# A change to a kernel

A Trainium2 kernel in raw Bass for eight cores. Each change is traced through the code before it is run; then its result is given, and at the end why.

## The inputs

From the reference program:

~~~python
kernel_name = 'mk_seq_postln_d1_jaxref_1024_7f197d'
~~~

The reference program's inputs, by name, type and shape, before any split over the cores:

~~~text
L0_attn_x: float32 [8, 2048, 1024]
L0_attn_W_qkv: float32 [3072, 1024]
L0_attn_b_qkv: float32 [3072]
L0_attn_W_gate: float32 [1024, 1024]
L0_attn_b_gate: float32 [1024]
L0_ffn_wqkv: float32 [2, 1024, 1536]
L0_ffn_q_scale: float32 [2, 64]
L0_ffn_k_scale: float32 [2, 64]
L0_ffn_wo: float32 [2, 512, 1024]
L0_ffn_ln_g: float32 [2, 1024]
L0_ffn_ln_b: float32 [2, 1024]
L0_ffn_w1: float32 [2, 1024, 5460]
L0_ffn_b1: float32 [2, 5460]
L0_ffn_w2: float32 [2, 2730, 1024]
L0_ffn_b2: float32 [2, 1024]
~~~

## The kernel

This version passes the check below. Parts that the changes do not touch are left out, as marked.

~~~python
import numpy as np
import ml_dtypes
from contextlib import ExitStack
import concourse.bass as bass
import concourse.mybir as mybir
from concourse.alu_op_type import AluOpType as OP
from concourse.bass_utils import run_bass_kernel_spmd
F32 = mybir.dt.float32
BF16 = mybir.dt.bfloat16
FP16 = mybir.dt.float16
AX = mybir.AxisListType
AF = mybir.ActivationFunctionType
BB = ml_dtypes.bfloat16
T, D, DJ = 2048, 1024, 8
NB, BT = 4, 512
XW = 16 + BT
HEADS, DH, INNER = 8, 64, 512
WIN = 512
HID = 2730
NPC = 22
TAIL = HID - 21 * 128
QK_SCALE = 8.0
NSTEP = 8
NSLOT = 5
NLOAD = 19
C_K, C_V, C_G, C_Q = 0, 8, 16, 24
C_L, C_LW = 32, 70
O_B1A, O_B1G, O_B2, O_LG, O_LB, O_KS, O_QS = 0, 22, 44, 52, 60, 68, 69
N_VEC = C_L + 2 * C_LW
SEM_NAMES = (
    "const_in", "x_in0", "x_in1", "x_in2", "x_in3", "wqkv_in", "wo_in", "tab_in",
    "slot_in0", "slot_in1", "slot_in2", "slot_in3", "slot_in4", "prep",
    "filled",
    "k_sb", "kv", "cum", "carry", "t1", "g_lin", "g_exp", "g_ln", "gate", "gated", "s_sum",
    "l_sq", "l_m2", "l_var", "l_ln", "l_rs", "l_mr", "l_mul", "l_ap", "hn", "halo",
    "x1_st0", "x1_st1", "x1_st2", "x1_st3",
    "z_sq", "ss_ln", "rn", "zn", "rot_a", "rot_b", "roped", "v_sb",
    "s_min", "p_exp", "den", "p_norm", "pt_in0", "pt_in1", "o_sb", "x2",
    "gelu", "hg", "x3",
    "x1_ld", "y_add", "out_st0", "out_st1", "out_st2", "out_st3",
) + tuple(f"wa_in{m}" for m in range(8))
def weave(main, side, lo=0.0, hi=1.0):
    out, n, k = [], len(main), 0
    for i, p in enumerate(main):
        out.append(p)
        f = ((i + 1) / n - lo) / (hi - lo)
        upto = len(side) if i == n - 1 else max(0, min(len(side), int(round(f * len(side)))))
        out += side[k:upto]
        k = max(k, upto)
    return out
def a0_pieces(b):
    return [("a0", b, m, x) for m in range(DJ) for x in "KVGQ"]
def ln_stats(kind, i):
    return [("lst", kind, i, j) for j in range(DJ)] + [("lch", kind, i)]
def qkv_pieces(n):
    out = []
    for c in range(DJ + 3):
        if c < DJ:
            out.append(("qk", n, c))
        if 1 <= c <= DJ:
            out.append(("ss", n, c - 1))
        if c >= 3:
            out.append(("ro", n, c - 3))
        if 2 <= c <= DJ + 1:
            out.append(("zn", n, c - 2))
        if c % 2 == 1 and c < DJ:
            out.append(("v", n, c // 2))
    return out
def attn_pieces(n):
    out = []
    for u in range(16 + 3):
        if u < 16:
            out.append(("sc", n, u))
        if 1 <= u <= 16:
            out.append(("nm", n, u - 1))
        if u >= 3:
            out.append(("av", n, u - 3))
            if (u - 3) % 4 == 3:
                out.append(("ot", n, (u - 3) // 4))
    return out
def w1_pieces(n):
    return [("w1", n, c, x) for c in range(NPC - 1) for x in "ga"] + [("w1", n, NPC - 1, "t")]
def w2_pieces(n):
    return [("w2", n, dc, h) for dc in range(DJ) for h in range(2)]
def build_order():
    o = []
    lap = [[("lap", b, jp) for jp in range(4)] for b in range(NB)]
    wo = [[("wo", n, m) for m in range(DJ)] for n in range(NSTEP)]
    hn = [[("hn", n, h) for h in range(2)] for n in range(NSTEP)]
    o += a0_pieces(0) + ln_stats("A", 0)
    o += weave(a0_pieces(1), lap[0] + qkv_pieces(0)) + ln_stats("A", 1)
    o += weave(a0_pieces(2), lap[1] + attn_pieces(0) + wo[0] + qkv_pieces(1)) + ln_stats("A", 2)
    o += weave(a0_pieces(3), lap[2] + attn_pieces(1)) + ln_stats("A", 3)
    o += lap[3] + ln_stats("F", 0) + hn[0]
    for n in range(NSTEP):
        l, b = n // NB, n % NB
        side = [("hal", n)]
        if n + 1 < NSTEP:
            side += wo[n + 1]
        if l == 1 and b > 0:
            side += fin_pieces(b - 1)
        o += weave(w1_pieces(n), side, 0.0, 0.5)
        if n + 1 < NSTEP:
            o += ln_stats("F", n + 1)
        if n + 2 < NSTEP:
            q = qkv_pieces(n + 2)
            o += q[:3] + [hn[n + 1][0]] + q[3:8] + [hn[n + 1][1]] + q[8:]
            o += weave(w2_pieces(n), attn_pieces(n + 2))
        else:
            o += weave(w2_pieces(n), hn[n + 1] if n + 1 < NSTEP else [])
    o += fin_pieces(NB - 1)
    return o
def fin_pieces(b):
    return [("yadd", b, h) for h in range(2)] + ln_stats("Y", b) + [("yap", b, j) for j in range(DJ)]
class Prog:
    def __init__(self, nc):
        self.nc = nc
        self.st = ExitStack()
        self.order = build_order()
        self._number()
        self._declare_dram()
        self._alloc()
        self.S = {n: self.st.enter_context(nc.semaphore(n)) for n in SEM_NAMES}
    def _number(self):
        self.F, self.RB, self.SQ = {}, {}, {}
        self.LQ, self.LAP, self.HC, self.NAP = {}, {}, {}, {}
        filled = ring = sq = lq = ap = halo = 0
        for p in self.order:
            k = p[0]
            if k in ("a0", "v", "wo", "w1") or (k == "w2" and p[3] == 0):
                self.RB[p[:3] if k == "w2" else p] = ring % 3
                ring += 1
            if k in ("a0", "lst", "qk", "ss", "zn", "v", "sc", "av", "wo", "w1") \
                    or (k == "w2" and p[3] == 1):
                filled += 1
                self.F[p] = filled
            if k in ("lst", "qk"):
                self.SQ[p] = sq % 4
                sq += 1
            if k == "lch":
                self.LQ[p[1:]] = lq
                self.LAP[p[1:]] = ap
                lq += 1
            if k in ("lap", "hn", "yap"):
                ap += 1
                self.NAP[p] = ap
            if k == "lap" and p[2] == 3 and p[1] < NB - 1:
                halo += 1
                self.HC["x1", p[1] + 1] = halo
            if k == "hal":
                n, b = p[1], p[1] % NB
                if b < NB - 1:
                    halo += 1
                    self.HC["x2", n + 1] = halo
                if 1 <= n < NB:
                    halo += 1
                    self.HC["x3", n] = halo
        for p in self.order:
            if p[0] == "lst":
                self.LQ[p[1:3]] = self.LQ[p[1], p[2]]
    def _declare_dram(self):
        nc = self.nc
        def inp(name, shape, dt=F32):
            return nc.dram_tensor(name, shape, dt, kind="ExternalInput").ap()
        self.dx = inp("xT", [NB, 128, DJ * BT])
        self.dwa = inp("wa", [8, 128, 4096])
        self.dwqkv = inp("wqkv_i", [2, 128, 12288])
        self.dwo = inp("wo_i", [2, 128, 4096])
        self.dw1 = inp("w1_i", [2, 11, 128, 4096])
        self.dw2 = inp("w2_i", [2, DJ, 128, NPC * 128])
        self.dvec = inp("vecs", [128, N_VEC])
        self.dtab = inp("rope", [NB, 128, 4 * BT], FP16)
        self.dmask = inp("mask", [128, 256], BF16)
        self.deye = inp("eye", [128, 128], BF16)
        self.dones = inp("onem", [128, 128], BF16)
        self.dbd = inp("bd", [128, 128], BF16)
        self.dsw = inp("sw", [128, 128], FP16)
        self.dout = nc.dram_tensor("outT", [D, T], F32, kind="ExternalOutput").ap()
        self.dx1 = nc.dram_tensor("x1h", [NB, 128, DJ * BT], BF16, kind="Internal").ap()
    def sb(self, name, cols, dtype=BF16):
        return self.st.enter_context(self.nc.sbuf_tensor(name, [128, cols], dtype))
    def _alloc(self):
        self.XT = self.sb("XT", DJ * NB * XW)
# ... lines 184 to 191 left out
        self.SQB = self.sb("SQB", 4 * BT)
# ... lines 193 to 196 left out
        self.P = self.sb("P", 2 * 1280)
        self.PT = self.sb("PT", 2 * 1280)
# ... lines 199 to 221 left out
        self.ONEM = self.sb("ONEM", 128)
        self.BD = self.sb("BD", 128)
        self.EYE = self.sb("EYE", 128)
        self.SW = self.sb("SW", 128, FP16)
        ps = self.st.enter_context(self.nc.psum_tensor("pR", [128, 3 * 512], F32))
        self.pS = self.st.enter_context(self.nc.psum_tensor("pS", [128, 2048], F32))
        self.pO = self.st.enter_context(self.nc.psum_tensor("pO", [128, 512], F32))
        self.ring = [ps[:, 512 * k:512 * (k + 1)] for k in range(3)]
        self.XTv = self.XT[:].rearrange("p (j b n) -> p j b n", j=DJ, b=NB)
    def x(self, j, b, shift=0):
        o = (j * NB + b) * XW + 16 - shift
        return self.XT[:, o:o + BT]
    def xs(self, j, b):
        return self.x(j, b, 1 if j >= 4 else 0)
    def xj(self, j0, j1, b, shift=0):
        return self.XTv[:, j0:j1, b, 16 - shift:XW - shift]
    def slot(self, i):
        return self.WA[:, 4096 * (i % NSLOT):4096 * (i % NSLOT + 1)]
    def hg(self, c):
        o = 4096 * NSLOT + 512 * c
        return self.WA[:, o:o + 512]
    def sbank(self, k):
        return self.pS[:, 512 * k:512 * (k + 1)]
    def vec(self, l, o):
        c = C_L + C_LW * l + o
        return self.VEC[:, c:c + 1]
    def kt(self, g, slot, lo, hi):
        o = (g * 2 + slot) * BT
        return self.KT[:, o + lo:o + hi]
    def lsrc(self, kind, i, j):
        if kind == "A":
            return self.SB[:, BT * j:BT * (j + 1)]
        if kind == "F":
            return self.xs(j, i % NB)
        return self.x(j, i)
    @staticmethod
    def window(n, t):
        return (4 - t if n % NB else 0), t + 1
    def pe(self, e):
        S, F = self.S, self.F
        free = [None, None, None]
        n_sc = n_zn = n_ss = n_ro = n_ln = n_ot = 0
        e.wait_ge(S["const_in"], 96)
        for p in self.order:
            k = p[0]
            if p in self.RB:
                r = self.RB[p]
                if free[r]:
                    e.wait_ge(S[free[r][0]], free[r][1])
                bank = self.ring[r]
            if k == "a0":
                _, b, m, x = p
                i = 8 * b + m
                if m == 0 and x == "K":
                    e.wait_ge(S[f"x_in{b}"], 16)
                if b == 0 and x == "K":
                    e.wait_ge(S[f"wa_in{m}"], 16)
                w0 = 4096 * m + 1024 * "KVGQ".index(x)
                for j in range(DJ):
                    ins = e.matmul(bank, self.WA[:, w0 + 128 * j:w0 + 128 * (j + 1)], self.x(j, b),
                                   start=(j == 0), stop=(j == DJ - 1))
                ins.then_inc(S["filled"], 1)
                free[r] = ({"K": "k_sb", "V": "kv", "G": "g_lin", "Q": "t1"}[x], i + 1)
            elif k == "lst":
                _, kind, i, j = p
                q = self.LQ[kind, i]
                if j == 0:
                    if n_sc:
                        e.wait_ge(S["p_exp"], 2 * n_sc)
                    if n_zn:
                        e.wait_ge(S["zn"], n_zn)
                        e.wait_ge(S["ss_ln"], n_ss)
                    if q:
                        e.wait_ge(S["l_mr"], q)
                e.wait_ge(S["l_sq"], 8 * q + j + 1)
                sq = self.SQB[:, BT * self.SQ[p]:BT * (self.SQ[p] + 1)]
                e.matmul(self.sbank(2), self.ONEM[:], self.lsrc(kind, i, j),
                         start=(j == 0), stop=(j == DJ - 1))
                e.matmul(self.sbank(3), self.ONEM[:], sq,
                         start=(j == 0), stop=(j == DJ - 1)).then_inc(S["filled"], 1)
                n_ln = q + 1
            elif k == "qk":
                _, n, c = p
                l, b = n // NB, n % NB
                if c == 0:
                    if l == 0:
                        e.wait_ge(S["l_ap"], self.NAP["lap", b, 3])
                        e.wait_ge(S["wqkv_in"], 48)
                        e.wait_ge(S["prep"], 6)
                        if b:
                            e.wait_ge(S["halo"], self.HC["x1", b])
                    else:
                        e.wait_ge(S["x3"], 8 * (b + 1))
                        e.wait_ge(S["wqkv_in"], 96)
                        if b:
                            e.wait_ge(S["halo"], self.HC["x3", b])
                    if n_sc:
                        e.wait_ge(S["p_exp"], 2 * n_sc)
                if c == 2 and n_ln:
                    e.wait_ge(S["l_mr"], n_ln)
                if c >= 3:
                    e.wait_ge(S["zn"], 8 * n + c - 2)
                elif n:
                    e.wait_ge(S["zn"], 8 * n)
                for j in range(DJ):
                    o = 1024 * c + 128 * j
                    ins = e.matmul(self.sbank(c % 3), self.WQKV[:, o:o + 128], self.xs(j, b),
                                   start=(j == 0), stop=(j == DJ - 1))
                ins.then_inc(S["filled"], 1)
            elif k == "ss":
                _, n, c = p
# ... lines 333 to 338 left out
                q = self.SQ["qk", n, c]
                e.matmul(self.sbank(3), self.BD[:], self.SQB[:, BT * q:BT * (q + 1)],
                         start=True, stop=True).then_inc(S["filled"], 1)
                n_ss += 1
            elif k == "ro":
                n_ro += 1
            elif k == "zn":
                _, n, c = p
                e.wait_ge(S["zn"], 8 * n + c + 1)
                if n_ro:
                    e.wait_ge(S["rot_b"], n_ro)
                if c == 0 and n_ot:
                    e.wait_ge(S["o_sb"], n_ot)
                e.matmul(self.pO[:], self.SW[:], self.ZN[:],
                         start=True, stop=True).then_inc(S["filled"], 1)
                n_zn += 1
            elif k == "v":
                _, n, t = p
                b = n % NB
                for j in range(DJ):
                    ins = e.matmul(bank, self.xs(j, b)[:, 128 * t:128 * (t + 1)],
                                   self.WQKV[:, 8192 + 512 * j:8192 + 512 * (j + 1)],
                                   start=(j == 0), stop=(j == DJ - 1))
                ins.then_inc(S["filled"], 1)
                free[r] = ("v_sb", 4 * n + t + 1)
            elif k == "sc":
# ... lines 365 to 368 left out
                if u == 0:
                    e.wait_ge(S["zn"], 8 * n + 8)
                    e.wait_ge(S["ss_ln"], 8 * n + 8)
                if n_ln:
                    e.wait_ge(S["l_mr"], n_ln)
                if n_sc:
                    e.wait_ge(S["p_exp"], 2 * n_sc)
                before, own = self.window(n, t)
                last = before + own - 1
# ... lines 378 to 388 left out
                for i, (kslot, lo, hi, o) in enumerate(parts):
                    ends = i == len(parts) - 1 or parts[i + 1][3] // 512 > o // 512
                    for hd in range(2):
                        h = slice(64 * hd, 64 * hd + 64)
                        ins = e.matmul(self.pS[:, 1024 * hd + o:1024 * hd + o + hi - lo],
                                       self.QT[h, BT * g + 128 * t:BT * g + 128 * (t + 1)],
                                       self.kt(g, kslot, lo, hi)[h, :], start=False, stop=ends)
                ins.then_inc(S["filled"], 1)
                n_sc += 1
            elif k == "av":
                _, n, u = p
                g, t = u // 4, u % 4
                U = 16 * n + u
                e.wait_ge(S["v_sb"], 4 * n + t + 1)
                if t == 0:
                    if n_ot:
                        e.wait_ge(S["o_sb"], n_ot)
                    e.wait_ge(S["rot_b"], n_ro)
                e.wait_ge(S[f"pt_in{U % 2}"], 16 * (U // 2 + 1))
                before, own = self.window(n, t)
                nch = before + own
                for kc in range(nch):
                    vt = 4 * (1 - n % 2) + t + kc if kc < before else 4 * (n % 2) + kc - before
                    for hd in range(2):
                        o = 1280 * (U % 2) + 128 * (nch * hd + kc)
                        ins = e.matmul(self.pO[64 * hd:64 * hd + 64, 128 * t:128 * (t + 1)],
                                       self.V[:, BT * vt + 64 * (2 * g + hd):
                                              BT * vt + 64 * (2 * g + hd + 1)],
                                       self.PT[:, o:o + 128], start=(kc == 0), stop=(kc == nch - 1))
                ins.then_inc(S["filled"], 1)
            elif k == "ot":
                n_ot += 1
            elif k == "wo":
                _, n, m = p
                if m == 0:
                    e.wait_ge(S["o_sb"], 4 * n + 4)
                    e.wait_ge(S["wo_in"], 16 * (n // NB + 1))
                for g in range(4):
                    ins = e.matmul(bank, self.WO[:, 1024 * g + 128 * m:1024 * g + 128 * (m + 1)],
                                   self.OT[:, BT * g:BT * (g + 1)], start=(g == 0), stop=(g == 3))
                ins.then_inc(S["filled"], 1)
                free[r] = ("x2", 8 * n + m + 1)
            elif k == "w1":
# ... lines 432 to 437 left out
                for j in range(DJ):
                    if c == 0 and x == "g":
                        e.wait_ge(S["hn"], 8 * n + j + 1)
                    ins = e.matmul(bank[0:wd, :],
                                   self.slot(i)[:, w0 + 128 * j:w0 + 128 * j + wd],
                                   self.HN[:, BT * j:BT * (j + 1)],
                                   start=(j == 0), stop=(j == DJ - 1))
                ins.then_inc(S["filled"], 1)
                free[r] = ("gelu" if x == "g" else "hg", NPC * n + c + 1)
            elif k == "w2":
                _, n, dc, h = p
                i = NLOAD * n + 11 + dc
                r = self.RB[p[:3]]
                bank = self.ring[r]
                if h == 0:
                    if free[r]:
                        e.wait_ge(S[free[r][0]], free[r][1])
                    e.wait_ge(S[f"slot_in{i % NSLOT}"], 16 * (i // NSLOT + 1))
                for pc in range(11 * h, 11 * h + 11):
                    if dc == 0:
                        e.wait_ge(S["hg"], NPC * n + pc + 1)
                    kk = 128 if pc < NPC - 1 else TAIL
                    ins = e.matmul(bank, self.slot(i)[0:kk, 128 * pc:128 * (pc + 1)],
                                   self.hg(pc)[0:kk, :], start=(pc == 0), stop=(pc == NPC - 1))
                if h == 1:
                    ins.then_inc(S["filled"], 1)
                    free[r] = ("x3", 8 * n + dc + 1)
    def act(self, e):
        S, F = self.S, self.F
        sq_user = [0, 0, 0, 0]
        e.wait_ge(S["const_in"], 96)
        e.wait_ge(S["prep"], 6)
        for p in self.order:
# ... lines 471 to 488 left out
                e.wait_ge(S["g_exp"], i + 1)
                e.activation(self.E, self.E, AF.Ln, bias=self.CST[:, 1:2]).then_inc(S["g_ln"], 1)
                e.wait_ge(S["g_ln"], i + 1)
                if i:
                    e.wait_ge(S["gated"], i)
                e.activation(self.GS, self.E, AF.Exp, scale=-1.0).then_inc(S["gate"], 1)
            elif k == "lst":
                _, kind, i, j = p
                q = self.LQ[kind, i]
                if kind == "A":
                    e.wait_ge(S["s_sum"], 8 * i + j + 1)
                elif kind == "F":
                    e.wait_ge(S["x2"], 8 * i + j + 1)
                    if j == 4 and i % NB:
                        e.wait_ge(S["halo"], self.HC["x2", i])
                else:
                    e.wait_ge(S["y_add"], 2 * i + j // 4 + 1)
                s = self.SQ[p]
                if sq_user[s]:
                    e.wait_ge(S["filled"], sq_user[s])
                e.activation(self.SQB[:, BT * s:BT * (s + 1)], self.lsrc(kind, i, j),
                             AF.Square).then_inc(S["l_sq"], 1)
                sq_user[s] = F[p]
            elif k == "lch":
                _, kind, i = p
                q = self.LQ[kind, i]
                e.wait_ge(S["filled"], F["lst", kind, i, DJ - 1])
                if q:
                    e.wait_ge(S["l_rs"], q)
                e.activation(self.V1[:], self.sbank(2), AF.Square).then_inc(S["l_m2"], 1)
                e.wait_ge(S["l_var"], q + 1)
                e.activation(self.V1[:], self.V1[:], AF.Ln).then_inc(S["l_ln"], 1)
                e.wait_ge(S["l_ln"], q + 1)
                if self.LAP[kind, i]:
                    e.wait_ge(S["l_ap"], self.LAP[kind, i])
                e.activation(self.RH[:] if kind == "F" else self.R[:], self.V1[:], AF.Exp,
                             scale=-0.5).then_inc(S["l_rs"], 1)
            elif k == "qk":
# ... lines 527 to 529 left out
                if sq_user[s]:
                    e.wait_ge(S["filled"], sq_user[s])
                e.activation(self.SQB[:, BT * s:BT * (s + 1)], self.sbank(c % 3),
                             AF.Square).then_inc(S["z_sq"], 1)
                sq_user[s] = F["ss", n, c]
            elif k == "ss":
# ... lines 536 to 539 left out
                if m >= 2:
                    e.wait_ge(S["zn"], m - 1)
                e.activation(rn, self.sbank(3), AF.Ln, bias=self.CST[:, 2:3]).then_inc(S["ss_ln"], 1)
                e.wait_ge(S["ss_ln"], m + 1)
                e.activation(rn, rn, AF.Exp, scale=-0.5).then_inc(S["rn"], 1)
            elif k == "v":
# ... lines 546 to 548 left out
                e.copy(self.V[:, BT * vt:BT * (vt + 1)],
                       self.ring[self.RB[p]]).then_inc(S["v_sb"], 1)
            elif k == "sc":
                _, n, u = p
                U = 16 * n + u
                w = 128 * sum(self.window(n, u % 4))
                for hd in range(2):
                    cc = 2 * (U % 2) + hd
                    e.wait_ge(S["s_min"], 2 * U + hd + 1)
                    if hd == 0 and U >= 2:
                        e.wait_ge(S[f"pt_in{U % 2}"], 16 * (U // 2))
                    e.activation(self.P[:, 1280 * (U % 2) + w * hd:1280 * (U % 2) + w * (hd + 1)],
                                 self.pS[:, 1024 * hd:1024 * hd + w], AF.Exp,
                                 bias=self.NM[:, cc:cc + 1], scale=-1.0,
                                 accum_out=self.DEN[:, cc:cc + 1]).then_inc(S["p_exp"], 1)
            elif k == "ot":
                _, n, g = p
                e.wait_ge(S["filled"], F["av", n, 4 * g + 3])
                e.copy(self.OT[:, BT * g:BT * (g + 1)], self.pO[:]).then_inc(S["o_sb"], 1)
            elif k == "w1" and p[3] != "a":
                _, n, c, x = p
                m = NPC * n + c
# ... lines 571 to 580 left out
    def dve(self, e):
        S, F = self.S, self.F
        halo = 0
# ... lines 584 to 594 left out
        for p in self.order:
# ... lines 596 to 670 left out
            elif k == "hn":
# ... lines 672 to 680 left out
                if h and b:
                    e.wait_ge(S["halo"], self.HC["x2", n])
                e.tensor_tensor(half, self.xj(4 * h, 4 * h + 4, b, h),
                                self.RH[:].unsqueeze(1).broadcast_to((128, 4, BT)),
# ... lines 685 to 690 left out
                for j in range(4 * h, 4 * h + 4):
                    hj = self.HN[:, BT * j:BT * (j + 1)]
                    e.tensor_scalar(hj, hj, self.vec(l, O_LG + j), self.vec(l, O_LB + j),
                                    op0=OP.mult, op1=OP.add).then_inc(S["hn"], 1)
            elif k == "zn":
                _, n, c = p
# ... lines 697 to 701 left out
                e.scalar_tensor_tensor(self.ZN[:], self.sbank(c % 3), scale,
                                       self.RN[:, BT * (c % 2):BT * (c % 2 + 1)],
                                       op0=OP.mult, op1=OP.mult).then_inc(S["zn"], 1)
                e.wait_ge(S["zn"], m + 1)
                if c == 0:
                    e.wait_ge(S["tab_in"], 16 * (n + 1))
                o = BT * (2 if c % 2 == 0 else 0)
                e.tensor_tensor(self.RA[:], self.ZN[:], self.TAB[:, o:o + BT],
                                op=OP.mult).then_inc(S["rot_a"], 1)
            elif k == "ro":
                _, n, c = p
                m = 8 * n + c
                g = c // 2
                o = BT * (3 if c % 2 == 0 else 1)
                e.wait_ge(S["filled"], F["zn", n, c])
                if m:
                    e.wait_ge(S["roped"], m)
                e.tensor_tensor(self.RBT[:], self.pO[:], self.TAB[:, o:o + BT],
                                op=OP.mult).then_inc(S["rot_b"], 1)
                e.wait_ge(S["rot_a"], m + 1)
                e.wait_ge(S["rot_b"], m + 1)
                dst = self.kt(g, n % 2, 0, BT) if c % 2 == 0 else self.QT[:, BT * g:BT * (g + 1)]
                e.tensor_tensor(dst, self.RA[:], self.RBT[:], op=OP.add).then_inc(S["roped"], 1)
            elif k == "sc":
                _, n, u = p
                U = 16 * n + u
                w = 128 * sum(self.window(n, u % 4))
                for hd in range(2):
# ... lines 730 to 732 left out
                    if hd == 0 and U >= 2:
                        e.wait_ge(S["p_exp"], 2 * U - 2)
                    e.tensor_reduce(self.NM[:, cc:cc + 1], self.pS[:, 1024 * hd:1024 * hd + w],
                                    axis=AX.X, op=OP.min).then_inc(S["s_min"], 1)
            elif k == "nm":
                _, n, u = p
                U = 16 * n + u
                w = 128 * sum(self.window(n, u % 4))
                e.wait_ge(S["p_exp"], 2 * U + 2)
                if U:
                    e.wait_ge(S["p_norm"], 2 * U)
                e.reciprocal(self.RC[:], self.DEN[:, 2 * (U % 2):2 * (U % 2) + 2]
                             ).then_inc(S["den"], 1)
                e.wait_ge(S["den"], U + 1)
                for hd in range(2):
                    o = 1280 * (U % 2) + w * hd
                    e.tensor_scalar(self.P[:, o:o + w], self.P[:, o:o + w], self.RC[:, hd:hd + 1],
                                    None, op0=OP.mult).then_inc(S["p_norm"], 1)
            elif k == "wo":
                _, n, m = p
                l, b = n // NB, n % NB
                e.wait_ge(S["filled"], F[p])
                if m == 0:
                    if l == 0:
                        e.wait_ge(S["l_ap"], self.NAP["lap", b, 3])
                        e.wait_ge(S[f"x1_st{b}"], 16)
                        if b < NB - 1:
                            e.wait_ge(S["halo"], self.HC["x1", b + 1])
                    else:
                        e.wait_ge(S["x3"], 8 * (b + 1))
                        if b < NB - 1:
                            e.wait_ge(S["halo"], self.HC["x3", b + 1])
                e.tensor_tensor(self.x(m, b), self.ring[self.RB[p]], self.x(m, b),
                                op=OP.add).then_inc(S["x2"], 1)
            elif k == "hal":
                _, n = p
                b = n % NB
                e.wait_ge(S["halo"], halo)
                if b < NB - 1:
                    e.wait_ge(S["filled"], max(F["qk", n + 1, 7], F["v", n + 1, 3]))
                    e.wait_ge(S["x2"], 8 * n + 8)
                    e.tensor_copy(self.XTv[:, 4:8, b + 1, 15:16],
                                  self.XTv[:, 4:8, b, XW - 1:XW]).then_inc(S["halo"], 1)
                    halo += 1
                if 1 <= n < NB:
                    e.wait_ge(S["l_ap"], self.NAP["hn", n, 1])
                    e.wait_ge(S["x3"], 8 * n)
                    e.tensor_copy(self.XTv[:, 4:8, n, 15:16],
                                  self.XTv[:, 4:8, n - 1, XW - 1:XW]).then_inc(S["halo"], 1)
                    halo += 1
            elif k == "w1" and p[3] != "g":
# ... lines 784 to 787 left out
                e.wait_ge(S["filled"], F[p])
                e.wait_ge(S["gelu"], m + 1)
                e.scalar_tensor_tensor(self.hg(c)[0:wd, :], self.ring[self.RB[p]][0:wd, :],
                                       self.vec(n // NB, O_B1A + c)[0:wd, :],
                                       self.GT[0:wd, g0:g0 + BT],
                                       op0=OP.add, op1=OP.mult).then_inc(S["hg"], 1)
            elif k == "w2" and p[3] == 1:
                _, n, dc, _ = p
                b = n % NB
                e.wait_ge(S["filled"], F[p])
                if dc == 0:
                    e.wait_ge(S["x2"], 8 * n + 8)
                    if b < NB - 1:
                        e.wait_ge(S["halo"], self.HC["x2", n + 1])
                xt = self.x(dc, b)
                e.scalar_tensor_tensor(xt, self.ring[self.RB[p[:3]]], self.vec(n // NB, O_B2 + dc), xt,
# ... lines 804 to 826 left out
    def pool(self, e):
        S, F = self.S, self.F
        def x_load(b):
            e.dma_start(out=self.xj(0, DJ, b),
                        in_=self.dx[b].rearrange("p (j n) -> p j n", j=DJ)).then_inc(S[f"x_in{b}"], 16)
        def wqkv_load(l):
            for c in range(3):
                e.dma_start(out=self.WQKV[:, 4096 * c:4096 * (c + 1)],
                            in_=self.dwqkv[l][:, 4096 * c:4096 * (c + 1)]).then_inc(S["wqkv_in"], 16)
        def slot_load(i):
            n, q = i // NLOAD, i % NLOAD
            l, sem = n // NB, S[f"slot_in{i % NSLOT}"]
            if q < 11:
                w = 4096 if q < 10 else 3072
                e.dma_start(out=self.slot(i)[:, 0:w], in_=self.dw1[l, q][:, 0:w]).then_inc(sem, 16)
            else:
                e.dma_start(out=self.slot(i)[:, 0:128 * NPC],
                            in_=self.dw2[l, q - 11]).then_inc(sem, 16)
# ... lines 845 to 853 left out
        for p in self.order:
# ... lines 855 to 857 left out
                slot_load(p[2])
            elif k == "w1" and ((p[2] % 2 == 1 and p[3] == "a") or p[3] == "t"):
                e.wait_ge(S["filled"], F[p])
                i = NLOAD * p[1] + p[2] // 2 + NSLOT
                if i < NLOAD * NSTEP:
                    slot_load(i)
            elif k == "w2" and p[3] == 1:
                if p[1] == 2 and p[2] == 0:
                    e.wait_ge(S["filled"], F["wo", 3, 7])
                    e.dma_start(out=self.WO[:], in_=self.dwo[1]).then_inc(S["wo_in"], 16)
                e.wait_ge(S["filled"], F[p])
                i = NLOAD * p[1] + 11 + p[2] + NSLOT
                if i < NLOAD * NSTEP:
                    slot_load(i)
            elif k == "sc" and p[1] == 3 and p[2] == 0:
                e.wait_ge(S["filled"], max(F["qk", 3, 7], F["v", 3, 3]))
                wqkv_load(1)
    def sp(self, e):
        S = self.S
        def x1_load(b):
            e.dma_start(out=self.SB[:], in_=self.dx1[b]).then_inc(S["x1_ld"], 16)
        e.dma_start(out=self.VEC[:], in_=self.dvec).then_inc(S["const_in"], 16)
        e.dma_start(out=self.ONEM[:], in_=self.dones).then_inc(S["const_in"], 16)
        e.dma_start(out=self.BD[:], in_=self.dbd).then_inc(S["const_in"], 16)
        e.dma_start(out=self.EYE[:], in_=self.deye).then_inc(S["const_in"], 16)
        e.dma_start(out=self.SW[:], in_=self.dsw).then_inc(S["const_in"], 16)
        e.dma_start(out=self.MASK[:], in_=self.dmask).then_inc(S["const_in"], 16)
        e.dma_start(out=self.TAB[:], in_=self.dtab[0]).then_inc(S["tab_in"], 16)
        for p in self.order:
# ... lines 887 to 890 left out
                e.dma_start(out=self.dx1[b].rearrange("p (j n) -> p j n", j=DJ),
                            in_=self.xj(0, DJ, b)).then_inc(S[f"x1_st{b}"], 16)
            elif k == "ro" and p[2] == 7 and p[1] + 1 < NSTEP:
                n = p[1] + 1
                e.wait_ge(S["roped"], 8 * n)
                e.dma_start(out=self.TAB[:], in_=self.dtab[n % NB]).then_inc(S["tab_in"], 16)
            elif k == "nm":
                _, n, u = p
                U = 16 * n + u
                w = 128 * sum(self.window(n, u % 4))
                e.wait_ge(S["p_norm"], 2 * U + 2)
                if U >= 2:
                    ahead = ("av", n, u - 2) if u >= 2 else ("av", n - 1, u + 14)
                    e.wait_ge(S["filled"], self.F[ahead])
                o = 1280 * (U % 2)
                e.dma_start_transpose(
                    out=self.PT[:, o:o + 2 * w].rearrange("p (c q) -> p c q", q=128),
                    in_=self.P[:, o:o + 2 * w]).then_inc(S[f"pt_in{U % 2}"], 16)
            elif k == "w2" and p[1] >= NB and p[2] == 0 and p[3] == 0:
                b = p[1] - NB
                e.wait_ge(S[f"x1_st{b}"], 16)
                if b == 0:
                    e.wait_ge(S["l_ap"], self.NAP["lap", NB - 1, 3])
                else:
                    for s in range(4):
# ... lines 916 to 926 left out
    def build(self):
        with self.nc.Block() as blk:
            blk.sync(self.sp)
            blk.gpsimd(self.pool)
            blk.tensor(self.pe)
            blk.vector(self.dve)
            blk.scalar(self.act)
        self.st.close()
# ... lines 935 to 959 left out
def build_and_run(in_maps):
    nc = bass.Bass("TRN2", target_bir_lowering=False, dynamic_dma_scratch_size=8192)
    Prog(nc).build()
    return run_bass_kernel_spmd(nc, in_maps, core_ids=list(range(len(in_maps))))
def make_in_maps(L0_attn_x, L0_attn_W_qkv, L0_attn_b_qkv, L0_attn_W_gate, L0_attn_b_gate,
# ... lines 965 to 977 left out
    wo = np.ascontiguousarray(
        np.asarray(L0_ffn_wo).reshape(2, 4, 128, D).transpose(0, 2, 1, 3).reshape(2, 128, 4096))
    w1 = np.asarray(L0_ffn_w1).reshape(2, DJ, 128, 2 * HID).transpose(0, 2, 1, 3)
# ... lines 981 to 988 left out
    w2 = np.zeros((2, NPC * 128, D), f)
# ... lines 990 to 996 left out
    for l in range(2):
# ... lines 998 to 1005 left out
        v[:, O_KS] = np.tile(np.asarray(L0_ffn_k_scale)[l], 2)
        v[:, O_QS] = np.tile(np.asarray(L0_ffn_q_scale)[l], 2)
# ... lines 1008 to 1012 left out
def kernel(**inputs):
    in_maps = make_in_maps(**inputs)
    res = build_and_run(in_maps)
    return np.stack([np.asarray(r["outT"]).T for r in res.results])
~~~

## The check

Each version is built for the chip and then run in the instruction-level simulator with its race detector on. The run must end, and the outputs must be finite and agree with the reference within bounds. A version can fail by a data race, a semaphore race, a deadlock, NaN or inf, wrong values, a read of memory that it has not written, or a refusal by the build. The simulator fills memory that was never written with NaN and refuses most reads of bytes that still belong to an earlier tile.

## Change 1, to the kernel above

~~~diff
--- before.py
+++ after.py
@@ -35,7 +35,7 @@
     "l_sq", "l_m2", "l_var", "l_ln", "l_rs", "l_mr", "l_mul", "l_ap", "hn", "halo",
     "x1_st0", "x1_st1", "x1_st2", "x1_st3",
     "z_sq", "ss_ln", "rn", "zn", "rot_a", "rot_b", "roped", "v_sb",
-    "s_min", "p_exp", "den", "p_norm", "pt_in0", "pt_in1", "o_sb", "x2",
+    "s_min", "p_exp", "den", "p_norm", "pt_a", "pt_b", "o_sb", "x2",
     "gelu", "hg", "x3",
     "x1_ld", "y_add", "out_st0", "out_st1", "out_st2", "out_st3",
 ) + tuple(f"wa_in{m}" for m in range(8))
@@ -49,39 +49,54 @@
         k = max(k, upto)
     return out
 def a0_pieces(b):
-    return [("a0", b, m, x) for m in range(DJ) for x in "KVGQ"]
+    return [("a0", b, m, x) for m in range(DJ) for x in "GKVQ"]
 def ln_stats(kind, i):
-    return [("lst", kind, i, j) for j in range(DJ)] + [("lch", kind, i)]
+    out = [("lq", kind, i, 0)]
+    for j in range(DJ):
+        if j + 1 < DJ:
+            out.append(("lq", kind, i, j + 1))
+        out.append(("lst", kind, i, j))
+    return out + [("lch", kind, i)]
 def qkv_pieces(n):
     out = []
-    for c in range(DJ + 3):
+    for c in range(DJ + 2):
+        if c >= 2:
+            out.append(("zn", n, c - 2))
         if c < DJ:
             out.append(("qk", n, c))
         if 1 <= c <= DJ:
             out.append(("ss", n, c - 1))
-        if c >= 3:
-            out.append(("ro", n, c - 3))
-        if 2 <= c <= DJ + 1:
-            out.append(("zn", n, c - 2))
         if c % 2 == 1 and c < DJ:
             out.append(("v", n, c // 2))
+        if c >= 2:
+            out += [("zs", n, c - 2), ("ro", n, c - 2)]
     return out
-def attn_pieces(n):
-    out = []
-    for u in range(16 + 3):
+def attn_pieces(n, fill=()):
+    out, k = [], 0
+    for u in range(16 + 2):
+        if 1 <= u <= 16:
+            out.append(("nm", n, u - 1))
         if u < 16:
             out.append(("sc", n, u))
+        upto = len(fill) * (2 * u + 1) // 33
+        out += fill[k:upto]
+        k = max(k, upto)
+        if u >= 2:
+            out.append(("av", n, u - 2))
+            if (u - 2) % 4 == 3:
+                out.append(("ot", n, (u - 2) // 4))
         if 1 <= u <= 16:
-            out.append(("nm", n, u - 1))
-        if u >= 3:
-            out.append(("av", n, u - 3))
-            if (u - 3) % 4 == 3:
-                out.append(("ot", n, (u - 3) // 4))
+            out.append(("tp", n, u - 1, 0))
+        upto = len(fill) * (2 * u + 2) // 33
+        out += fill[k:upto]
+        k = max(k, upto)
+        if 1 <= u <= 16:
+            out.append(("tp", n, u - 1, 1))
     return out
 def w1_pieces(n):
     return [("w1", n, c, x) for c in range(NPC - 1) for x in "ga"] + [("w1", n, NPC - 1, "t")]
 def w2_pieces(n):
-    return [("w2", n, dc, h) for dc in range(DJ) for h in range(2)]
+    return [("w2", n, dc, h) for dc in range(DJ) for h in range(4)]
 def build_order():
     o = []
     lap = [[("lap", b, jp) for jp in range(4)] for b in range(NB)]
@@ -90,7 +105,7 @@
     o += a0_pieces(0) + ln_stats("A", 0)
     o += weave(a0_pieces(1), lap[0] + qkv_pieces(0)) + ln_stats("A", 1)
     o += weave(a0_pieces(2), lap[1] + attn_pieces(0) + wo[0] + qkv_pieces(1)) + ln_stats("A", 2)
-    o += weave(a0_pieces(3), lap[2] + attn_pieces(1)) + ln_stats("A", 3)
+    o += lap[2] + attn_pieces(1, a0_pieces(3)) + ln_stats("A", 3)
     o += lap[3] + ln_stats("F", 0) + hn[0]
     for n in range(NSTEP):
         l, b = n // NB, n % NB
@@ -100,14 +115,17 @@
         if l == 1 and b > 0:
             side += fin_pieces(b - 1)
         o += weave(w1_pieces(n), side, 0.0, 0.5)
+        w2 = w2_pieces(n)
         if n + 1 < NSTEP:
-            o += ln_stats("F", n + 1)
+            o += w2[:2] + ln_stats("F", n + 1)
+            w2 = w2[2:]
         if n + 2 < NSTEP:
             q = qkv_pieces(n + 2)
-            o += q[:3] + [hn[n + 1][0]] + q[3:8] + [hn[n + 1][1]] + q[8:]
-            o += weave(w2_pieces(n), attn_pieces(n + 2))
+            q = q[:3] + [hn[n + 1][0]] + q[3:12] + [hn[n + 1][1]] + q[12:]
+            o += weave(q, w2[:8])
+            o += attn_pieces(n + 2, w2[8:])
         else:
-            o += weave(w2_pieces(n), hn[n + 1] if n + 1 < NSTEP else [])
+            o += weave(w2, hn[n + 1] if n + 1 < NSTEP else [])
     o += fin_pieces(NB - 1)
     return o
 def fin_pieces(b):
@@ -124,17 +142,25 @@
     def _number(self):
         self.F, self.RB, self.SQ = {}, {}, {}
         self.LQ, self.LAP, self.HC, self.NAP = {}, {}, {}, {}
-        filled = ring = sq = lq = ap = halo = 0
+        filled = sq = lq = ap = halo = 0
+        banks = [0, 1, 2]
         for p in self.order:
             k = p[0]
-            if k in ("a0", "v", "wo", "w1") or (k == "w2" and p[3] == 0):
-                self.RB[p[:3] if k == "w2" else p] = ring % 3
-                ring += 1
-            if k in ("a0", "lst", "qk", "ss", "zn", "v", "sc", "av", "wo", "w1") \
-                    or (k == "w2" and p[3] == 1):
+            if k in ("a0", "v", "wo", "w1", "tp") or (k == "w2" and p[3] == 0):
+                if k == "tp":
+                    r = 2
+                elif k == "w1" or (k == "wo" and p[1]):
+                    r = banks[0]
+                else:
+                    r = next(x for x in banks if x != 2)
+                banks.remove(r)
+                banks.append(r)
+                self.RB[p[:3] if k == "w2" else p] = r
+            if k in ("a0", "lst", "qk", "ss", "zs", "v", "sc", "tp", "av", "wo", "w1") \
+                    or (k == "w2" and p[3] == 3):
                 filled += 1
                 self.F[p] = filled
-            if k in ("lst", "qk"):
+            if k in ("lq", "qk"):
                 self.SQ[p] = sq % 4
                 sq += 1
             if k == "lch":
@@ -156,7 +182,7 @@
                     halo += 1
                     self.HC["x3", n] = halo
         for p in self.order:
-            if p[0] == "lst":
+            if p[0] in ("lq", "lst"):
                 self.LQ[p[1:3]] = self.LQ[p[1], p[2]]
     def _declare_dram(self):
         nc = self.nc
@@ -227,6 +253,7 @@
         self.pS = self.st.enter_context(self.nc.psum_tensor("pS", [128, 2048], F32))
         self.pO = self.st.enter_context(self.nc.psum_tensor("pO", [128, 512], F32))
         self.ring = [ps[:, 512 * k:512 * (k + 1)] for k in range(3)]
+        self.pT = ps[:, 1024:1536].bitcast(BF16)
         self.XTv = self.XT[:].rearrange("p (j b n) -> p j b n", j=DJ, b=NB)
     def x(self, j, b, shift=0):
         o = (j * NB + b) * XW + 16 - shift
@@ -272,9 +299,9 @@
             if k == "a0":
                 _, b, m, x = p
                 i = 8 * b + m
-                if m == 0 and x == "K":
+                if m == 0 and x == "G":
                     e.wait_ge(S[f"x_in{b}"], 16)
-                if b == 0 and x == "K":
+                if b == 0 and x == "G":
                     e.wait_ge(S[f"wa_in{m}"], 16)
                 w0 = 4096 * m + 1024 * "KVGQ".index(x)
                 for j in range(DJ):
@@ -294,10 +321,10 @@
                     if q:
                         e.wait_ge(S["l_mr"], q)
                 e.wait_ge(S["l_sq"], 8 * q + j + 1)
-                sq = self.SQB[:, BT * self.SQ[p]:BT * (self.SQ[p] + 1)]
+                sq = self.SQ["lq", kind, i, j]
                 e.matmul(self.sbank(2), self.ONEM[:], self.lsrc(kind, i, j),
                          start=(j == 0), stop=(j == DJ - 1))
-                e.matmul(self.sbank(3), self.ONEM[:], sq,
+                e.matmul(self.sbank(3), self.ONEM[:], self.SQB[:, BT * sq:BT * (sq + 1)],
                          start=(j == 0), stop=(j == DJ - 1)).then_inc(S["filled"], 1)
                 n_ln = q + 1
             elif k == "qk":
@@ -342,7 +369,7 @@
                 n_ss += 1
             elif k == "ro":
                 n_ro += 1
-            elif k == "zn":
+            elif k == "zs":
                 _, n, c = p
                 e.wait_ge(S["zn"], 8 * n + c + 1)
                 if n_ro:
@@ -395,16 +422,29 @@
                                        self.kt(g, kslot, lo, hi)[h, :], start=False, stop=ends)
                 ins.then_inc(S["filled"], 1)
                 n_sc += 1
+            elif k == "tp":
+                _, n, u, hd = p
+                U = 16 * n + u
+                w = 128 * sum(self.window(n, u % 4))
+                e.wait_ge(S["p_norm"], 2 * U + hd + 1)
+                for c in range(w // 128):
+                    o = 1280 * (U % 2) + w * hd + 128 * c
+                    ins = e.transpose(self.pT[:, 128 * c:128 * (c + 1)], self.P[:, o:o + 128],
+                                      self.EYE[:])
+                ins.then_inc(S["filled"], 1)
+                free[2] = ("pt_b" if hd else "pt_a", U + 1)
             elif k == "av":
                 _, n, u = p
                 g, t = u // 4, u % 4
                 U = 16 * n + u
-                e.wait_ge(S["v_sb"], 4 * n + t + 1)
+                if u < 4:
+                    e.wait_ge(S["v_sb"], 4 * n + t + 1)
                 if t == 0:
                     if n_ot:
                         e.wait_ge(S["o_sb"], n_ot)
                     e.wait_ge(S["rot_b"], n_ro)
-                e.wait_ge(S[f"pt_in{U % 2}"], 16 * (U // 2 + 1))
+                e.wait_ge(S["pt_a"], U + 1)
+                e.wait_ge(S["pt_b"], U + 1)
                 before, own = self.window(n, t)
                 nch = before + own
                 for kc in range(nch):
@@ -453,13 +493,13 @@
                     if free[r]:
                         e.wait_ge(S[free[r][0]], free[r][1])
                     e.wait_ge(S[f"slot_in{i % NSLOT}"], 16 * (i // NSLOT + 1))
-                for pc in range(11 * h, 11 * h + 11):
+                for pc in range((0, 6, 11, 17)[h], (6, 11, 17, 22)[h]):
                     if dc == 0:
                         e.wait_ge(S["hg"], NPC * n + pc + 1)
                     kk = 128 if pc < NPC - 1 else TAIL
                     ins = e.matmul(bank, self.slot(i)[0:kk, 128 * pc:128 * (pc + 1)],
                                    self.hg(pc)[0:kk, :], start=(pc == 0), stop=(pc == NPC - 1))
-                if h == 1:
+                if h == 3:
                     ins.then_inc(S["filled"], 1)
                     free[r] = ("x3", 8 * n + dc + 1)
     def act(self, e):
@@ -492,7 +532,7 @@
                 if i:
                     e.wait_ge(S["gated"], i)
                 e.activation(self.GS, self.E, AF.Exp, scale=-1.0).then_inc(S["gate"], 1)
-            elif k == "lst":
+            elif k == "lq":
                 _, kind, i, j = p
                 q = self.LQ[kind, i]
                 if kind == "A":
@@ -508,7 +548,7 @@
                     e.wait_ge(S["filled"], sq_user[s])
                 e.activation(self.SQB[:, BT * s:BT * (s + 1)], self.lsrc(kind, i, j),
                              AF.Square).then_inc(S["l_sq"], 1)
-                sq_user[s] = F[p]
+                sq_user[s] = F["lst", kind, i, j]
             elif k == "lch":
                 _, kind, i = p
                 q = self.LQ[kind, i]
@@ -556,11 +596,18 @@
                     cc = 2 * (U % 2) + hd
                     e.wait_ge(S["s_min"], 2 * U + hd + 1)
                     if hd == 0 and U >= 2:
-                        e.wait_ge(S[f"pt_in{U % 2}"], 16 * (U // 2))
+                        e.wait_ge(S["filled"], F["tp", n, u - 2, 1] if u >= 2 else F["tp", n - 1, u + 14, 1])
                     e.activation(self.P[:, 1280 * (U % 2) + w * hd:1280 * (U % 2) + w * (hd + 1)],
                                  self.pS[:, 1024 * hd:1024 * hd + w], AF.Exp,
                                  bias=self.NM[:, cc:cc + 1], scale=-1.0,
                                  accum_out=self.DEN[:, cc:cc + 1]).then_inc(S["p_exp"], 1)
+            elif k == "tp" and p[3] == 1:
+                _, n, u, _ = p
+                U = 16 * n + u
+                w = 128 * sum(self.window(n, u % 4))
+                o = 1280 * (U % 2) + w
+                e.wait_ge(S["filled"], F[p])
+                e.copy(self.PT[:, o:o + w], self.pT[:, 0:w]).then_inc(S["pt_b"], 1)
             elif k == "ot":
                 _, n, g = p
                 e.wait_ge(S["filled"], F["av", n, 4 * g + 3])
@@ -713,7 +760,7 @@
                 m = 8 * n + c
                 g = c // 2
                 o = BT * (3 if c % 2 == 0 else 1)
-                e.wait_ge(S["filled"], F["zn", n, c])
+                e.wait_ge(S["filled"], F["zs", n, c])
                 if m:
                     e.wait_ge(S["roped"], m)
                 e.tensor_tensor(self.RBT[:], self.pO[:], self.TAB[:, o:o + BT],
@@ -748,6 +795,13 @@
                     o = 1280 * (U % 2) + w * hd
                     e.tensor_scalar(self.P[:, o:o + w], self.P[:, o:o + w], self.RC[:, hd:hd + 1],
                                     None, op0=OP.mult).then_inc(S["p_norm"], 1)
+            elif k == "tp" and p[3] == 0:
+                _, n, u, _ = p
+                U = 16 * n + u
+                w = 128 * sum(self.window(n, u % 4))
+                o = 1280 * (U % 2)
+                e.wait_ge(S["filled"], F[p])
+                e.tensor_copy(self.PT[:, o:o + w], self.pT[:, 0:w]).then_inc(S["pt_a"], 1)
             elif k == "wo":
                 _, n, m = p
                 l, b = n // NB, n % NB
@@ -791,7 +845,7 @@
                                        self.vec(n // NB, O_B1A + c)[0:wd, :],
                                        self.GT[0:wd, g0:g0 + BT],
                                        op0=OP.add, op1=OP.mult).then_inc(S["hg"], 1)
-            elif k == "w2" and p[3] == 1:
+            elif k == "w2" and p[3] == 3:
                 _, n, dc, _ = p
                 b = n % NB
                 e.wait_ge(S["filled"], F[p])
@@ -861,7 +915,7 @@
                 i = NLOAD * p[1] + p[2] // 2 + NSLOT
                 if i < NLOAD * NSTEP:
                     slot_load(i)
-            elif k == "w2" and p[3] == 1:
+            elif k == "w2" and p[3] == 3:
                 if p[1] == 2 and p[2] == 0:
                     e.wait_ge(S["filled"], F["wo", 3, 7])
                     e.dma_start(out=self.WO[:], in_=self.dwo[1]).then_inc(S["wo_in"], 16)
@@ -894,18 +948,6 @@
                 n = p[1] + 1
                 e.wait_ge(S["roped"], 8 * n)
                 e.dma_start(out=self.TAB[:], in_=self.dtab[n % NB]).then_inc(S["tab_in"], 16)
-            elif k == "nm":
-                _, n, u = p
-                U = 16 * n + u
-                w = 128 * sum(self.window(n, u % 4))
-                e.wait_ge(S["p_norm"], 2 * U + 2)
-                if U >= 2:
-                    ahead = ("av", n, u - 2) if u >= 2 else ("av", n - 1, u + 14)
-                    e.wait_ge(S["filled"], self.F[ahead])
-                o = 1280 * (U % 2)
-                e.dma_start_transpose(
-                    out=self.PT[:, o:o + 2 * w].rearrange("p (c q) -> p c q", q=128),
-                    in_=self.P[:, o:o + 2 * w]).then_inc(S[f"pt_in{U % 2}"], 16)
             elif k == "w2" and p[1] >= NB and p[2] == 0 and p[3] == 0:
                 b = p[1] - NB
                 e.wait_ge(S[f"x1_st{b}"], 16)
~~~

### Trace

1. Hunks in order.
- `pt_in0/1` become `pt_a`, `pt_b`.
- `a0_pieces` issues G first. `ln_stats` gains `lq` pieces, one ahead of `lst`.
- `qkv_pieces`: `zn` moves to the front of a trip, with new `zs` pieces and `ro` at its end. `attn_pieces`: `nm` leads, `av` lags by 2, new `tp` pieces and a `fill` list.
- `w2_pieces` has four parts. `build_order` puts `a0(3)` inside `attn(1)` and w2 parts inside qkv and attention.
- `_number`: explicit bank choice; `tp` always takes bank 2. F gains `tp`, loses `zn` for `zs`, and closes w2 at h=3.
- `pT` is a BF16 view of ring bank 2.
- PE: a0 waits move to G; the swap matmul moves to `zs`; transposes; `av` waits on `pt_a`/`pt_b`.
- ACT: squares under `lq`, P reuse waits on F of `tp`, new PT copy. DVE: new PT copy. Pool and DVE w2 move to h=3. The SP transpose DMA is removed.

2. Bank 2 as transpose target. `ps[:, 1024:1536].bitcast(BF16)` is 1024 BF16 columns, 2 KiB, one bank. The widest unit has window 4+1=5, w=640, so 1280 bytes. The PSUM tensors are 6144+8192+2048 = 16384 bytes, so the bank is aligned. The Trainium skill says a transpose writes the input dtype uncast, and P is BF16; each 128-column output is an even run at a 4-byte boundary. EYE is covered by `const_in` 96. Legal.

3. Layout. The DMA gave PT chunk c the transpose of P chunk c over 2w columns. Now head hd, chunk c reads P at `1280*(U%2) + w*hd + 128*c`, and copies write PT at the same offset. `av` reads `128*(nch*hd+kc)`, with w=128*nch: the same place.

4. Waits removed with the SP block: `p_norm` 2U+2 and F of `av` u-2 (PT reuse).
- P: PE has `e.wait_ge(S["p_norm"], 2 * U + hd + 1)`; each head reads only its own half.
- PT: trip u+1 holds av(u-1), then tp(u,0). DVE's wait on F[tp(u,0)] and ACT's on F[tp(u,1)] come after av(u-2) on the `filled` count. The skill states that matmuls complete in program order, so the count implies av(u-2) finished. For n>0, u=0, the last av of the previous step is also earlier in the order.

5. P and DEN reuse. ACT at U=2 waits F["tp",0,0,1]; that transpose itself waited `p_norm` 2, so DEN was read and P normalised before the overwrite. At n=1,u=0 the key is ("tp",0,14,1), which exists. The tp of u-2 lies in trip u-1, before sc(u), so no cycle arises.

6. Bank 2 reuse. tp(u,0) sets `free[2]=("pt_a",U+1)`; tp(u,1) waits it, then sets `pt_b`. DVE increments `pt_a` and ACT `pt_b`, once per U, so U=5 gives 6 on each. The first w1 on bank 2 after the transposes waits `pt_b`; the first tp after w1 waits gelu or hg. Two engines never meet in the bank.

7. Can another group take the bank of an open w2 accumulation? `RB` is assigned at h=0, while `free` is only refreshed at h=3, so a second allocation in between would clobber it. Main list q has 44+2=46 pieces; eight side parts land after pieces 3, 9, 15, 21, 26, 32, 38, 44. These are dc0 h2,h3; dc1 h0..h3; dc2 h0,h1. The v pieces are at 5, 15, 26, 37.
- dc0 (bank X, opened before the ln stats) closes after 9; only v0 falls inside and takes Y.
- v1 at 15 takes X after dc0 closed, waiting on its `x3`. dc1 opens on Y; v2 at 26 takes X; dc1 closes after 32.
- v3 at 37 takes Y; dc2 opens on X after 38, and after that only tp (bank 2) and w2 use the ring.
No other bank 0/1 user appears twice in an open group, so the partial sums survive. At n=6 and 7 w2 is sequential apart from hn.

8. Fill lists. For `a0(3)`: 32*33//33=32 at u=16, all emitted. For w2 remainders: 32-2-8=22, also all emitted, starting at dc2 h2. An empty tuple extends harmlessly. The pc bounds 0,6,11,17,22 cover 22 chunks with start at 0 and stop at 21.

9. qkv reorder. Trip c: zn(c-2), qk(c), ss(c-1), v, zs(c-2), ro(c-2). PE qk(3) waits `zn` 8n+1, from the previous trip's zn(0): ready. zs(c) waits `zn` 8n+c+1 and `rot_b` at n_ro=8n+c, so pO is read before rewriting. ro(c) waits F["zs"]. RN: zn(c-2) leads, so the printed `zn` m-1 wait can be met. Lines 697-701 and 333-338 are left out; any use there of the dropped F["zn"] key cannot be judged.

10. `lq` look-ahead. Order is lq0, lq1, lst0, lq2, lst1. lq4 follows lst2 and reuses a slot whose user is at the latest lst0 when consecutive; `sq_user[s]=F["lst",...]` already counts earlier. `l_sq` still rises in j order, so lst j's wait 8q+j+1 matches. PE reads `self.SQ["lq",...]`, the written slot.

11. Order GKVQ. Banks alternate 0/1 with free waits on g_lin, k_sb, kv, t1, all from earlier pieces. `x_in` and `wa_in` waits move with the first reader, G. The ACT wait `gated` i refers to the previous index. Q stays last, so a release keyed on it holds; the DVE and pool bodies here are partly left out. a0(3) follows lap[2], so SB reuse is no earlier than before.

12. Early w2 parts. dc0 h0 waits hg from w1 pieces already issued. DVE's dc0 update now falls between the two hn halves, writing x(dc,b) while hn(n+1) reads block b+1 (n=3: writes block 3, reads block 0). The halo wait names an earlier `hal`. Pool's slot release is at h=3, after the last reader. `v_sb` only for u<4 suffices: u=0..3 already wait up to 4n+4.

13. Deadlock check. Every engine walks one order, and each printed new wait names an earlier piece, or an earlier engine's part of the same piece (PE then copy). Nothing waits forward.

14. Weighing. The riskiest new access is the PT overwrite without the old `av` wait, closed by `e.wait_ge(S["filled"], F[p])` following av(u-1) on PE. The shared w2 banks also come out disjoint by count. Remaining doubt lies in unseen lines. The forecast is a pass.

Verdict before the run: it passes the check (chance of passing: 85 in 100).

### Result

The version passed the check. It also gave the right result on a Trainium2 chip.

## Why change 1 passed

A near version failed with a data race:

~~~text
RaceCondition: Single-core race (core 0)
READ(XT) without proper synchronization with prior op WRITE(XT) that updates x_in0 to 16, but this READ only waited on x_in0 >= 0. The prior op is SDMA packets on SWDGE queue 0 (qPoolDynamic) engines 0,1,2,3,4,5,6,7,8,9,10,11,12,13,14,15 (#0 on engine 0).
Prior Instruction I-167 :  PL DMACopy out=[dt.bfloat16@XT_set+16:[[16896, 128], [2112, 8], [1, 512]]] in=[dt.float32@xT_set:[[512, 1024], [1, 1], [1, 512]]] queue=qPoolDynamic mode=Copy oob_is_err=True cce_op=AluOpType.bypass single_packet=False ant_dge_precooked=False  update:S[x_in0]+=16
[cut]
~~~

From that version to this one:

~~~diff
--- before.py
+++ after.py
@@ -300,7 +300,7 @@
                 _, b, m, x = p
                 i = 8 * b + m
-                if m == 0 and x == "K":
+                if m == 0 and x == "G":
                     e.wait_ge(S[f"x_in{b}"], 16)
-                if b == 0 and x == "K":
+                if b == 0 and x == "G":
                     e.wait_ge(S[f"wa_in{m}"], 16)
                 w0 = 4096 * m + 1024 * "KVGQ".index(x)
~~~

Moving G to the front of `a0_pieces` makes `("a0", 0, 0, "G")` the first reader of both `XT` and the first `WA` slice on the tensor engine. The `XT` bytes come from Pool's `x_load`, which adds 16 to `x_in0`.

Here the waits moved with the reader: `if m == 0 and x == "G":` guards `x_in{b}`, and `if b == 0 and x == "G":` guards `wa_in{m}`. Every G group therefore starts after its data landed, and the later K, V and Q groups follow on the same queue.

The near version keeps both tests on `"K"`. Its message shows a READ of `XT` that "only waited on x_in0 >= 0" against the DMA I-167. The reader is not named; it is likely the G matmul on `self.x(j, b)`, issued before K reaches the wait. `WA` and blocks 1 and 2 would be exposed alike (not run).

The rule comes from the message and the Trainium skill's DMA page: data has landed only at the full count of 16.

The other risk, `PT` reuse without the transpose DMA's `av` wait, is closed by `e.wait_ge(S["filled"], F[p])`: av(u-2) precedes that transpose on the tensor engine, whose matmuls complete in order.

The trace in hindsight. The forecast was right. Step 11 settled the near version's fault: "`x_in` and `wa_in` waits move with the first reader, G". Step 14 ranked the `PT` overwrite as riskiest; step 4 closes that soundly.

Step 7 has one false phrase: "At n=6 and 7 w2 is sequential apart from hn". At n=6 `w2[:2] + ln_stats("F", n + 1)` also puts the statistics for step 7 inside group dc0. They write `sbank(2)` and `sbank(3)`, not the ring, so the finding stands. Step 12's "DVE's dc0 update now falls between the two hn halves" holds only up to n=5: at n=6 the groups dc0 and dc1 close before the first half of `hn[7]`, which is harmless because they write block 2 and `hn` reads block 3. The 46 pieces, the v positions 5, 15, 26, 37 and the eight insertion points recount correctly.

Steps 9 and 11 left unprinted bodies open. The passing build and run settle the doubt about a leftover `F["zn"]` key.

To carry over. When the order in which a queue reads a buffer changes, check that each wait tied to the old first reader (here `x == "K"`) has moved to the new one.
